# A change to a kernel

A Trainium2 kernel in Tile for eight cores. Each change is traced through the code before it is run; then its result is given, and at the end why.

## The inputs

From the reference program:

~~~python
kernel_name = 'mk_flamingo_gated_d1_seqx_r2_3557a7'
~~~

The reference program's inputs, by name, type and shape, before any split over the cores:

~~~text
x: bfloat16 [16, 512, 512]
ctx_1024: bfloat16 [16, 512, 512]
g_xattn: bfloat16 [1]
g_ffn: bfloat16 [1]
L0_xattn_Wq: bfloat16 [512, 1024]
L0_xattn_Wk: bfloat16 [512, 1024]
L0_xattn_Wv: bfloat16 [512, 1024]
L0_xattn_Wo: bfloat16 [1024, 512]
L0_ffn_W_r: bfloat16 [512, 512]
L0_ffn_W_k: bfloat16 [512, 512]
L0_ffn_W_v: bfloat16 [512, 512]
L0_ffn_mu_r: bfloat16 [512]
L0_ffn_mu_k: bfloat16 [512]
~~~

## The kernel

This version passes the check below.

~~~python
from concourse import mybir
import concourse.bass as bass
from concourse.libnrt import PhysicalAddress, get_dma_mask_from_physical, logical_to_physical_core_id
F32 = mybir.dt.float32
BF = mybir.dt.bfloat16
I32 = mybir.dt.int32
AF = mybir.ActivationFunctionType
ALU = mybir.AluOpType
B = 2
S = 512
D = 512
H = 16
NP = 8
VW = 66
EPS = 1e-5
CLAMP = 60.0
def input_shard_spec():
    ax = ("core_a", "core_b", "hbm")
    return {"x": (ax, None, None), "ctx_1024": (ax, None, None)}
def kernel(tc, ins, outs):
    nc = tc.nc
    out = outs[0]
    x_d, c_d = ins["x"], ins["ctx_1024"]
    groups = [list(range(8))]
    with (
        tc.sbuf_pool(name="const", bufs=1) as cst,
        tc.sbuf_pool(name="work", bufs=2) as wk,
        tc.sbuf_pool(name="recv", bufs=1) as rp,
        tc.psum_pool(name="ps_s", bufs=2) as ps_s,
        tc.psum_pool(name="ps_m", bufs=2) as ps_m,
        tc.psum_pool(name="ps_o", bufs=1) as ps_o,
        tc.psum_pool(name="ps_t", bufs=1) as ps_t,
    ):
        x_sb = [cst.tile([128, 4, D], BF, name=f"x{b}") for b in range(B)]
        c_sb = [wk.tile([128, 4, D], BF, name="raw", bufs=3) for b in range(B)]
        wq = cst.tile([128, 4, 1024], BF, name="wq")
        wk_ = cst.tile([128, 4, 1024], BF, name="wk_")
        wv = cst.tile([128, 4, 1024], BF, name="wv")
        wo = cst.tile([128, 8, D], BF, name="wo")
        wfrT = cst.tile([128, 4, D], BF, name="wfrT")
        wfkT = cst.tile([128, 4, D], BF, name="wfkT")
        wfvT = cst.tile([128, 4, D], BF, name="wfvT")
        def load_act(dst, src, b, lo=0, hi=4):
            nc.sync.dma_start(out=dst[:, lo:hi, :],
                              in_=src[b].rearrange("(t p) d -> p t d", p=128)[:, lo:hi, :])
        def load_w(dst, name, lo=None, hi=None):
            src = ins[name].rearrange("(c p) n -> p c n", p=128)
            if lo is None:
                nc.sync.dma_start(out=dst[:], in_=src)
            else:
                nc.sync.dma_start(out=dst[:, :, lo:hi], in_=src[:, :, lo:hi])
        load_act(c_sb[0], c_d, 0, 0, 2)
        load_act(c_sb[0], c_d, 0, 2, 4)
        load_act(x_sb[0], x_d, 0)
        load_w(wk_, "L0_xattn_Wk", 0, 512)
        load_w(wq, "L0_xattn_Wq", 0, 512)
        load_w(wv, "L0_xattn_Wv", 0, 512)
        load_w(wk_, "L0_xattn_Wk", 512, 1024)
        load_w(wq, "L0_xattn_Wq", 512, 1024)
        load_w(wv, "L0_xattn_Wv", 512, 1024)
        mu = cst.tile([128, 2, 4], BF, name="mu")
        g_raw = cst.tile([128, 2], BF, name="g_raw")
        wfk = wk.tile([128, 4, D], BF, name="raw", bufs=3)
        load_w(wfk, "L0_ffn_W_k")
        load_act(c_sb[1], c_d, 1)
        load_act(x_sb[1], x_d, 1)
        load_w(wo, "L0_xattn_Wo")
        nc.sync.dma_start(out=mu[:, 0, :], in_=ins["L0_ffn_mu_r"].rearrange("(c p) -> p c", p=128))
        nc.sync.dma_start(out=mu[:, 1, :], in_=ins["L0_ffn_mu_k"].rearrange("(c p) -> p c", p=128))
        nc.sync.dma_start(out=g_raw[:, 0:1], in_=ins["g_xattn"][:].partition_broadcast(128))
        nc.sync.dma_start(out=g_raw[:, 1:2], in_=ins["g_ffn"][:].partition_broadcast(128))
        wfr = wk.tile([128, 4, D], BF, name="raw", bufs=3)
        load_w(wfr, "L0_ffn_W_r")
        wfv = wk.tile([128, 4, D], BF, name="raw", bufs=3)
        load_w(wfv, "L0_ffn_W_v")
        ident = cst.tile([128, 128], BF, name="ident")
        nc.gpsimd.memset(ident[:], 1.0)
        nc.gpsimd.affine_select(ident[:], ident[:], [[-1, 128]], ALU.is_equal, 0.0,
                                base=0, channel_multiplier=1)
        vaug = [cst.tile([128, 4, H, VW], BF, name=f"vaug{b}") for b in range(B)]
        nc.gpsimd.memset(vaug[0][:, :, :, 64:66], 1.0)
        band = cst.tile([128, 2, 384], BF, name="band")
        nc.gpsimd.memset(band[:], 8.0 * CLAMP)
        for lo, sgn in ((0, -1), (256, 1)):
            blk = band[:, :, lo:lo + 128]
            nc.gpsimd.affine_select(blk, blk, [[0, 2], [sgn, 128]], ALU.is_ge, -16384.0,
                                    base=0, channel_multiplier=-sgn)
        nc.gpsimd.memset(vaug[1][:, :, :, 64:66], 1.0)
        every = [rp.tile([128, 7, D], BF, name=f"every{i}") for i in range(4)]
        for e in every:
            nc.gpsimd.memset(e[:].rearrange("p r d -> p (r d)").bitcast(F32), 0.0)
        muf = cst.tile([128, 2, 4], F32, name="muf")
        mub = cst.tile([128, 4, 128], BF, name="mub")
        gt = cst.tile([128, 2], F32, name="gt")
        rcs = cst.tile([128, 32, 4], F32, name="rcs")
        def small_consts():
            nc.vector.tensor_copy(muf[:], mu[:])
            nc.gpsimd.tensor_copy(mub[:], mu[:, 1, :].unsqueeze(2).to_broadcast([128, 4, 128]))
            nc.scalar.activation(gt[:], g_raw[:], AF.Tanh)
            nc.vector.tensor_scalar(gt[:, 1:2], gt[:, 1:2], 0.5, None, ALU.mult)
        def rstd_of(var, n):
            v = wk.tile([128, n], F32, name=f"nv{n}")
            nc.vector.tensor_scalar(v[:], var, EPS, None, ALU.add)
            y = wk.tile([128, n], F32, name=f"ny{n}", bufs=4)
            yi = y[:].bitcast(I32)
            nc.vector.tensor_scalar(yi, v[:].bitcast(I32), 1, None, ALU.logical_shift_right)
            nc.vector.tensor_scalar(yi, yi, -1.0, float(0x5F3759DF), ALU.mult, ALU.add)
            q = wk.tile([128, n], F32, name=f"nq{n}")
            for _ in range(2):
                if n == 1:
                    nc.vector.scalar_tensor_tensor(q[:], y[:], y[:], v[:], ALU.mult, ALU.mult)
                else:
                    nc.vector.tensor_tensor(q[:], y[:], y[:], ALU.mult)
                    nc.vector.tensor_tensor(q[:], q[:], v[:], ALU.mult)
                nc.vector.tensor_scalar(q[:], q[:], -0.5, 1.5, ALU.mult, ALU.add)
                nc.vector.tensor_tensor(y[:], y[:], q[:], ALU.mult)
            return y
        def transpose_block(dst, src, on_act=False):
            pt = ps_t.tile([128, 1024], BF, name="pt")
            for c in range(4):
                nc.tensor.transpose(pt[:, c * 128:(c + 1) * 128], src[:, c * 128:(c + 1) * 128], ident[:])
            res = pt[:, 0:512].rearrange("p (c t) -> p c t", c=4)
            if on_act:
                nc.scalar.activation(dst, res, AF.Copy)
            else:
                nc.vector.tensor_copy(dst, res)
        def stats(mv, src):
            st = wk.tile([128, 6], F32, name="st")
            nc.vector.bn_stats(st[:], src)
            nc.vector.bn_aggr(mv, st[:])
        cT = [None] * B
        xnT = [None] * B
        def prep_c(b, ts, on_act):
            if cT[b] is None:
                cT[b] = wk.tile([128, 4, S], BF, name="cT")
            for t in ts:
                transpose_block(cT[b][:, :, t * 128:(t + 1) * 128], c_sb[b][:, t, :], on_act)
        mv4 = {}
        def prep_x_stats(b):
            mv = wk.tile([128, 4, 2], F32, name="mv4")
            for t in range(4):
                stats(mv[:, t, :], x_sb[b][:, t, :])
            mv4[b] = (mv, rstd_of(mv[:, :, 1], 4))
        def prep_x(b, ts):
            if xnT[b] is None:
                xnT[b] = wk.tile([128, 4, S], BF, name="xnT")
            mv, rs = mv4[b]
            for t in ts:
                xn = wk.tile([128, D], BF, name="xn", bufs=2)
                nc.vector.tensor_scalar(xn[:], x_sb[b][:, t, :], mv[:, t, 0:1], rs[:, t:t + 1],
                                        ALU.subtract, ALU.mult)
                transpose_block(xnT[b][:, :, t * 128:(t + 1) * 128], xn[:], on_act=t % 2 == 1)
        def transpose_weight(raw, dst):
            for t in range(4):
                transpose_block(dst[:, :, t * 128:(t + 1) * 128], raw[:, t, :], on_act=t % 2 == 1)
        def proj_v(b, t, n):
            pm = ps_m.tile([128, 512], F32, name="pm")
            for c in range(4):
                nc.tensor.matmul(pm[:], lhsT=cT[b][:, c, t * 128:(t + 1) * 128],
                                 rhs=wv[:, c, n * 512:(n + 1) * 512], start=c == 0, stop=c == 3)
            nc.scalar.activation(vaug[b][:, t, n * 8:(n + 1) * 8, 0:64],
                                 pm[:].rearrange("p (h d) -> p h d", h=8), AF.Copy)
        kT, qT = {}, {}
        def proj(dst, nm, w, src, b, p):
            pm = ps_m.tile([128, 512], F32, name="pm")
            for c in range(4):
                nc.tensor.matmul(pm[:], lhsT=w[:, c, p * 128:(p + 1) * 128], rhs=src[b][:, c, :],
                                 start=c == 0, stop=c == 3)
            t = wk.tile([128, S], BF, name=nm, bufs=12)
            nc.scalar.activation(t[:], pm[:], AF.Copy)
            dst[b, p] = t
        def proj_k(b, p):
            proj(kT, "kT", wk_, cT, b, p)
        def proj_q(b, p):
            proj(qT, "qT", wq, xnT, b, p)
        def kblocks(i):
            return [j for j in (i - 1, i, i + 1) if 0 <= j < 4]
        def scores(b, i, p):
            js = kblocks(i)
            w = 128 * len(js)
            k, q = kT[b, p], qT[b, p]
            sp = ps_s.tile([128, 2, 512], F32, name="sp")
            for n, j in enumerate(js):
                for h in range(2):
                    nc.tensor.matmul(sp[:, h, n * 128:(n + 1) * 128],
                                     lhsT=k[64 * h:64 * h + 64, j * 128:(j + 1) * 128],
                                     rhs=q[64 * h:64 * h + 64, i * 128:(i + 1) * 128], start=True, stop=True)
            sc = wk.tile([128, 2, 384], F32, name="sc", bufs=3)
            off = 128 if i == 0 else 0
            PT = wk.tile([128, 2, 384], BF, name="PT", bufs=4)
            nc.vector.scalar_tensor_tensor(sc[:, :, 0:w], sp[:, :, 0:w], -8.0 * CLAMP,
                                           band[:, :, off:off + w], ALU.max, ALU.min)
            nc.scalar.activation(PT[:, :, 0:w], sc[:, :, 0:w], AF.Exp, scale=0.125)
            return PT
        ons, pos, ots = {}, {}, {}
        def attend(b, i, p, PT):
            js = kblocks(i)
            r = b * 4 + i
            if p == 0:
                ons[r] = wk.tile([128, 1024], BF, name="on", bufs=2)
            if p % 2 == 0:
                pos[r] = ps_o.tile([128, 4, 65], F32, name="po")
            po = pos[r]
            for h in range(2):
                for n, j in enumerate(js):
                    nc.tensor.matmul(po[:, 2 * (p % 2) + h, :], lhsT=PT[:, h, n * 128:(n + 1) * 128],
                                     rhs=vaug[b][:, j, 2 * p + h, 0:65],
                                     start=n == 0, stop=n == len(js) - 1)
            if p % 2:
                rc = rcs[:, r * 4 + p // 2, :].unsqueeze(2)
                nc.vector.reciprocal(rc, po[:, :, 64:65])
                g = p // 2
                nc.vector.tensor_tensor(ons[r][:, g * 256:(g + 1) * 256].rearrange("p (h d) -> p h d", h=4),
                                        po[:, :, 0:64], rc.to_broadcast([128, 4, 64]), ALU.mult)
            if p in (3, 7):
                if p == 3:
                    ots[r] = wk.tile([128, 8, 128], BF, name="ot", bufs=2)
                transpose_block(ots[r][:, p - 3:p + 1, :], ons[r][:, (p - 3) * 128:(p + 1) * 128])
        x1s = {}
        x2T = {}
        mixed = {}
        def out_proj(b, t):
            r = b * 4 + t
            pm = ps_m.tile([128, 512], F32, name="pm")
            for p in range(NP):
                nc.tensor.matmul(pm[:], lhsT=ots[r][:, p, :], rhs=wo[:, p, :],
                                 start=p == 0, stop=p == NP - 1)
            x1 = wk.tile([128, D], F32, name="x1", bufs=3)
            nc.vector.scalar_tensor_tensor(x1[:], pm[:], gt[:, 0:1], x_sb[b][:, t, :], ALU.mult, ALU.add)
            x1s[r] = x1
            mv = wk.tile([128, 2], F32, name="mv1", bufs=4)
            stats(mv[:], x1[:])
            rs = rstd_of(mv[:, 1:2], 1)
            nb = wk.tile([128, 1], F32, name="nb", bufs=4)
            nc.vector.scalar_tensor_tensor(nb[:], mv[:, 0:1], -1.0, rs[:], ALU.mult, ALU.mult)
            xn = wk.tile([128, D], BF, name="xn", bufs=2)
            nc.scalar.activation(xn[:], x1[:], AF.Identity, bias=nb[:], scale=rs[:])
            return xn
        def turn(b, t, xn):
            r = b * 4 + t
            x2 = wk.tile([128, 4, 130], BF, name="x2T", bufs=3)
            if t == 0:
                nc.gpsimd.memset(x2[:, :, 0:2], 0.0)
            else:
                nc.gpsimd.tensor_copy(x2[:, :, 0:2], x2T[r - 1][:, :, 128:130])
            transpose_block(x2[:, :, 2:130], xn[:], on_act=True)
            x2T[r] = x2
        def mix(b, t):
            r = b * 4 + t
            cur = x2T[r][:, :, 2:130]
            prv = x2T[r][:, :, 1:129]
            df = wk.tile([128, 4, 128], BF, name="df", bufs=2)
            nc.vector.tensor_tensor(df[:], cur, prv, ALU.subtract)
            xr = wk.tile([128, 4, 128], BF, name="xr", bufs=2)
            xk = wk.tile([128, 4, 128], BF, name="xk", bufs=2)
            nc.vector.tensor_tensor(xk[:], df[:], mub[:], ALU.mult)
            nc.vector.tensor_tensor(xk[:], xk[:], prv, ALU.add)
            for c in range(4):
                nc.gpsimd.tensor_scalar(xr[:, c, :], df[:, c, :], muf[:, 0, c:c + 1], None, ALU.mult)
            nc.gpsimd.tensor_tensor(xr[:], xr[:], prv, ALU.add)
            mixed[r] = (xr, xk)
        def ffn_k(b, t):
            xr, xk = mixed[b * 4 + t]
            pk = ps_m.tile([128, 512], F32, name="pm")
            for n in range(4):
                for c in range(4):
                    nc.tensor.matmul(pk[:, n * 128:(n + 1) * 128], lhsT=wfkT[:, c, n * 128:(n + 1) * 128],
                                     rhs=xk[:, c, :], start=c == 0, stop=c == 3)
            ka = wk.tile([128, 512], F32, name="ka", bufs=1)
            nc.scalar.activation(ka[:], pk[:], AF.Relu)
            ks = wk.tile([128, 512], BF, name="ks")
            nc.scalar.activation(ks[:], ka[:], AF.Square)
            return ks
        def ffn_r(b, t):
            xr, xk = mixed[b * 4 + t]
            pr = ps_m.tile([128, 512], F32, name="pm")
            for c in range(4):
                nc.tensor.matmul(pr[:], lhsT=xr[:, c, :], rhs=wfrT[:, c, :], start=c == 0, stop=c == 3)
            sg = wk.tile([128, D], F32, name="sg")
            nc.scalar.activation(sg[:], pr[:], AF.Tanh, scale=0.5)
            return sg
        def ffn_v(b, t, ks, sg):
            pv = ps_m.tile([128, 512], F32, name="pm")
            for c in range(4):
                nc.tensor.matmul(pv[:], lhsT=ks[:, c * 128:(c + 1) * 128], rhs=wfvT[:, c, :], start=c == 0, stop=c == 3)
            nc.vector.scalar_tensor_tensor(sg[:], sg[:], 1.0, pv[:], ALU.add, ALU.mult)
            y = wk.tile([128, D], BF, name="y")
            nc.vector.scalar_tensor_tensor(y[:], sg[:], gt[:, 1:2], x1s[b * 4 + t][:], ALU.mult, ALU.add)
            return y
        outv = out.rearrange("(r b) s d -> b s r d", r=8)
        def gather(cc, b, t, y):
            rows = slice(t * 128, (t + 1) * 128)
            nc.sync.dma_start(out=outv[b, rows, 0, :], in_=y[:])
            for arm in tc.SwitchCoreId([mybir.EngineType.Pool], n=256):
                first = arm.logical - arm.logical % 8
                phys = [logical_to_physical_core_id(first + r, arm.node_id_4, trn_type="TRN2") for r in range(8)]
                masks = [get_dma_mask_from_physical(p, phys[0]) for p in phys]
                r = arm.logical % 8
                if r:
                    to = PhysicalAddress.from_phys(phys[0])
                    cc.remote_dma(every[t][:, r - 1, :], y[:], remote_sem=cc.sems[t], pid=to.pnc,
                                  routing_id=to.rid, dma_engine_mask=masks[r])
                else:
                    if t == 0:
                        cc.wait_entry_barrier(synchronizes=[e[:] for e in every])
                    inc = sum(bin(m).count("1") for m in masks[1:])
                    cc.wait_inc(cc.sems[t], inc, acquire=[every[t][:]])
            nc.sync.dma_start(out=outv[b, rows, 1:8, :], in_=every[t][:])
        def post(b):
            with tc.collective(replica_groups=groups, shared_outs=[e[:] for e in every], sems=4,
                               stream=f"post{b}") as cc:
                for t in range(4):
                    while b * 4 + t not in done:
                        yield False
                    xn = out_proj(b, t)
                    yield True
                    yield True
                    turn(b, t, xn)
                    yield True
                    mix(b, t)
                    yield True
                    ks = ffn_k(b, t)
                    yield True
                    sg = ffn_r(b, t)
                    yield True
                    y = ffn_v(b, t, ks, sg)
                    gather(cc, b, t, y)
                    yield True
        done = set()
        def posts():
            yield from post(0)
            yield from post(1)
        units = [(r // 4, r % 4, p) for r in range(8) for p in range(NP)]
        before = {n: [] for n in range(64)}
        for p in range(NP):
            before[p] += [lambda p=p: proj_k(0, p), lambda p=p: proj_q(0, p)]
        before[2] += [lambda: proj_v(0, 0, 0), lambda: proj_v(0, 1, 0)]
        before[5] += [lambda: proj_v(0, 0, 1), lambda: proj_v(0, 1, 1)]
        before[8] += [small_consts, lambda: transpose_weight(wfk, wfkT)]
        before[9] += [lambda: proj_v(0, 2, 0), lambda: prep_c(1, (0, 1), False)]
        before[10] += [lambda: prep_c(1, (2, 3), False), lambda: prep_x_stats(1)]
        before[11] += [lambda: prep_x(1, (0, 1)), lambda: transpose_weight(wfr, wfrT)]
        before[12] += [lambda: prep_x(1, (2, 3)), lambda: proj_v(0, 2, 1)]
        before[13] += [lambda: transpose_weight(wfv, wfvT)]
        before[15] += [lambda: proj_v(0, 3, 0)]
        before[17] += [lambda: proj_v(0, 3, 1)]
        for p in range(4):
            before[19 + 3 * p] += [lambda p=p: proj_k(1, p)]
            before[20 + 3 * p] += [lambda p=p: proj_q(1, p)]
        for p in range(4, 8):
            before[32 + (p - 4)] += [lambda p=p: proj_k(1, p), lambda p=p: proj_q(1, p)]
        before[30] += [lambda: proj_v(1, 0, 0)]
        before[31] += [lambda: proj_v(1, 1, 0)]
        before[35] += [lambda: proj_v(1, 0, 1)]
        before[36] += [lambda: proj_v(1, 1, 1)]
        before[40] += [lambda: proj_v(1, 2, 0)]
        before[42] += [lambda: proj_v(1, 2, 1)]
        before[46] += [lambda: proj_v(1, 3, 0)]
        before[48] += [lambda: proj_v(1, 3, 1)]
        LA = 2
        prep_c(0, range(4), True)
        prep_x_stats(0)
        prep_x(0, range(4))
        back = posts()
        PTs = {}
        for n in range(64 + LA):
            if n < 64:
                for f in before[n]:
                    f()
                PTs[n] = scores(*units[n])
            m = n - LA
            if m >= 0:
                b, i, p = units[m]
                attend(b, i, p, PTs.pop(m))
                if p == 7:
                    done.add(b * 4 + i)
                next(back, None)
        for _ in back:
            pass
~~~

## The check

Each version is built for the chip and then run in the instruction-level simulator with its race detector on. The run must end, and the outputs must be finite and agree with the reference within bounds. A version can fail by a data race, a semaphore race, a deadlock, NaN or inf, wrong values, a read of memory that it has not written, or a refusal by the build. The simulator fills memory that was never written with NaN and refuses most reads of bytes that still belong to an earlier tile. Tile gives a tile its slot at its first write; tiles of one tag take their slots in the order in which the code first writes them, while other ready work may be reordered; a deadlock over slots is found when the kernel is built.

## Change 1, to the kernel above

~~~diff
--- before.py
+++ after.py
@@ -98,25 +98,21 @@
             nc.gpsimd.tensor_copy(mub[:], mu[:, 1, :].unsqueeze(2).to_broadcast([128, 4, 128]))
             nc.scalar.activation(gt[:], g_raw[:], AF.Tanh)
             nc.vector.tensor_scalar(gt[:, 1:2], gt[:, 1:2], 0.5, None, ALU.mult)
-        def rstd_of(var, n):
+        def rstd_of(eng, var, n):
             v = wk.tile([128, n], F32, name=f"nv{n}")
-            nc.vector.tensor_scalar(v[:], var, EPS, None, ALU.add)
+            eng.tensor_scalar(v[:], var, EPS, None, ALU.add)
             y = wk.tile([128, n], F32, name=f"ny{n}", bufs=4)
             yi = y[:].bitcast(I32)
-            nc.vector.tensor_scalar(yi, v[:].bitcast(I32), 1, None, ALU.logical_shift_right)
-            nc.vector.tensor_scalar(yi, yi, -1.0, float(0x5F3759DF), ALU.mult, ALU.add)
+            eng.tensor_scalar(yi, v[:].bitcast(I32), -0.5, float(0x5F3759DF), ALU.mult, ALU.add)
             q = wk.tile([128, n], F32, name=f"nq{n}")
             for _ in range(2):
-                if n == 1:
-                    nc.vector.scalar_tensor_tensor(q[:], y[:], y[:], v[:], ALU.mult, ALU.mult)
-                else:
-                    nc.vector.tensor_tensor(q[:], y[:], y[:], ALU.mult)
-                    nc.vector.tensor_tensor(q[:], q[:], v[:], ALU.mult)
-                nc.vector.tensor_scalar(q[:], q[:], -0.5, 1.5, ALU.mult, ALU.add)
-                nc.vector.tensor_tensor(y[:], y[:], q[:], ALU.mult)
+                eng.tensor_tensor(q[:], y[:], y[:], ALU.mult)
+                eng.tensor_tensor(q[:], q[:], v[:], ALU.mult)
+                eng.tensor_scalar(q[:], q[:], -0.5, 1.5, ALU.mult, ALU.add)
+                eng.tensor_tensor(y[:], y[:], q[:], ALU.mult)
             return y
         def transpose_block(dst, src, on_act=False):
-            pt = ps_t.tile([128, 1024], BF, name="pt")
+            pt = ps_t.tile([128, 512], BF, name="pt")
             for c in range(4):
                 nc.tensor.transpose(pt[:, c * 128:(c + 1) * 128], src[:, c * 128:(c + 1) * 128], ident[:])
             res = pt[:, 0:512].rearrange("p (c t) -> p c t", c=4)
@@ -136,11 +132,11 @@
             for t in ts:
                 transpose_block(cT[b][:, :, t * 128:(t + 1) * 128], c_sb[b][:, t, :], on_act)
         mv4 = {}
-        def prep_x_stats(b):
+        def prep_x_stats(b, eng):
             mv = wk.tile([128, 4, 2], F32, name="mv4")
             for t in range(4):
                 stats(mv[:, t, :], x_sb[b][:, t, :])
-            mv4[b] = (mv, rstd_of(mv[:, :, 1], 4))
+            mv4[b] = (mv, rstd_of(eng, mv[:, :, 1], 4))
         def prep_x(b, ts):
             if xnT[b] is None:
                 xnT[b] = wk.tile([128, 4, S], BF, name="xnT")
@@ -187,9 +183,12 @@
                                      rhs=q[64 * h:64 * h + 64, i * 128:(i + 1) * 128], start=True, stop=True)
             sc = wk.tile([128, 2, 384], F32, name="sc", bufs=3)
             off = 128 if i == 0 else 0
-            PT = wk.tile([128, 2, 384], BF, name="PT", bufs=4)
             nc.vector.scalar_tensor_tensor(sc[:, :, 0:w], sp[:, :, 0:w], -8.0 * CLAMP,
                                            band[:, :, off:off + w], ALU.max, ALU.min)
+            return sc
+        def expo(b, i, p, sc):
+            w = 128 * len(kblocks(i))
+            PT = wk.tile([128, 2, 384], BF, name="PT", bufs=4)
             nc.scalar.activation(PT[:, :, 0:w], sc[:, :, 0:w], AF.Exp, scale=0.125)
             return PT
         ons, pos, ots = {}, {}, {}
@@ -212,38 +211,49 @@
                 g = p // 2
                 nc.vector.tensor_tensor(ons[r][:, g * 256:(g + 1) * 256].rearrange("p (h d) -> p h d", h=4),
                                         po[:, :, 0:64], rc.to_broadcast([128, 4, 64]), ALU.mult)
-            if p in (3, 7):
-                if p == 3:
-                    ots[r] = wk.tile([128, 8, 128], BF, name="ot", bufs=2)
-                transpose_block(ots[r][:, p - 3:p + 1, :], ons[r][:, (p - 3) * 128:(p + 1) * 128])
+        def flip_on(r, half):
+            if half == 0:
+                ots[r] = wk.tile([128, 8, 128], BF, name="ot", bufs=2)
+            transpose_block(ots[r][:, 4 * half:4 * half + 4, :], ons[r][:, 512 * half:512 * half + 512])
         x1s = {}
         x2T = {}
-        mixed = {}
+        mixed, kss, sgs = {}, {}, {}
         def out_proj(b, t):
             r = b * 4 + t
             pm = ps_m.tile([128, 512], F32, name="pm")
             for p in range(NP):
                 nc.tensor.matmul(pm[:], lhsT=ots[r][:, p, :], rhs=wo[:, p, :],
                                  start=p == 0, stop=p == NP - 1)
+            pms[r] = pm
+        pms, xns = {}, {}
+        def norm2(b, t):
+            r = b * 4 + t
             x1 = wk.tile([128, D], F32, name="x1", bufs=3)
-            nc.vector.scalar_tensor_tensor(x1[:], pm[:], gt[:, 0:1], x_sb[b][:, t, :], ALU.mult, ALU.add)
+            nc.vector.scalar_tensor_tensor(x1[:], pms.pop(r)[:], gt[:, 0:1], x_sb[b][:, t, :], ALU.mult, ALU.add)
             x1s[r] = x1
+            st = wk.tile([128, 6], F32, name="st")
+            nc.vector.bn_stats(st[:], x1[:])
             mv = wk.tile([128, 2], F32, name="mv1", bufs=4)
-            stats(mv[:], x1[:])
-            rs = rstd_of(mv[:, 1:2], 1)
+            nc.vector.bn_aggr(mv[:], st[:])
+            rs = rstd_of(nc.gpsimd, mv[:, 1:2], 1)
             nb = wk.tile([128, 1], F32, name="nb", bufs=4)
-            nc.vector.scalar_tensor_tensor(nb[:], mv[:, 0:1], -1.0, rs[:], ALU.mult, ALU.mult)
+            nc.gpsimd.tensor_tensor(nb[:], mv[:, 0:1], rs[:], ALU.mult)
+            nc.gpsimd.tensor_scalar(nb[:], nb[:], -1.0, None, ALU.mult)
+            xns[r] = (rs, nb)
+        def apply2(b, t):
+            r = b * 4 + t
+            rs, nb = xns[r]
             xn = wk.tile([128, D], BF, name="xn", bufs=2)
-            nc.scalar.activation(xn[:], x1[:], AF.Identity, bias=nb[:], scale=rs[:])
-            return xn
-        def turn(b, t, xn):
+            nc.scalar.activation(xn[:], x1s[r][:], AF.Identity, bias=nb[:], scale=rs[:])
+            xns[r] = xn
+        def turn(b, t):
             r = b * 4 + t
             x2 = wk.tile([128, 4, 130], BF, name="x2T", bufs=3)
             if t == 0:
                 nc.gpsimd.memset(x2[:, :, 0:2], 0.0)
             else:
                 nc.gpsimd.tensor_copy(x2[:, :, 0:2], x2T[r - 1][:, :, 128:130])
-            transpose_block(x2[:, :, 2:130], xn[:], on_act=True)
+            transpose_block(x2[:, :, 2:130], xns.pop(r)[:], on_act=True)
             x2T[r] = x2
         def mix(b, t):
             r = b * 4 + t
@@ -270,7 +280,7 @@
             nc.scalar.activation(ka[:], pk[:], AF.Relu)
             ks = wk.tile([128, 512], BF, name="ks")
             nc.scalar.activation(ks[:], ka[:], AF.Square)
-            return ks
+            kss[b * 4 + t] = ks
         def ffn_r(b, t):
             xr, xk = mixed[b * 4 + t]
             pr = ps_m.tile([128, 512], F32, name="pm")
@@ -278,11 +288,15 @@
                 nc.tensor.matmul(pr[:], lhsT=xr[:, c, :], rhs=wfrT[:, c, :], start=c == 0, stop=c == 3)
             sg = wk.tile([128, D], F32, name="sg")
             nc.scalar.activation(sg[:], pr[:], AF.Tanh, scale=0.5)
-            return sg
-        def ffn_v(b, t, ks, sg):
+            sgs[b * 4 + t] = sg
+        def ffn_v(b, t):
+            ks = kss.pop(b * 4 + t)
             pv = ps_m.tile([128, 512], F32, name="pm")
             for c in range(4):
                 nc.tensor.matmul(pv[:], lhsT=ks[:, c * 128:(c + 1) * 128], rhs=wfvT[:, c, :], start=c == 0, stop=c == 3)
+            pms[b * 4 + t] = pv
+        def finish(b, t):
+            sg, pv = sgs.pop(b * 4 + t), pms.pop(b * 4 + t)
             nc.vector.scalar_tensor_tensor(sg[:], sg[:], 1.0, pv[:], ALU.add, ALU.mult)
             y = wk.tile([128, D], BF, name="y")
             nc.vector.scalar_tensor_tensor(y[:], sg[:], gt[:, 1:2], x1s[b * 4 + t][:], ALU.mult, ALU.add)
@@ -306,74 +320,70 @@
                     inc = sum(bin(m).count("1") for m in masks[1:])
                     cc.wait_inc(cc.sems[t], inc, acquire=[every[t][:]])
             nc.sync.dma_start(out=outv[b, rows, 1:8, :], in_=every[t][:])
-        def post(b):
-            with tc.collective(replica_groups=groups, shared_outs=[e[:] for e in every], sems=4,
-                               stream=f"post{b}") as cc:
-                for t in range(4):
-                    while b * 4 + t not in done:
-                        yield False
-                    xn = out_proj(b, t)
-                    yield True
-                    yield True
-                    turn(b, t, xn)
-                    yield True
-                    mix(b, t)
-                    yield True
-                    ks = ffn_k(b, t)
-                    yield True
-                    sg = ffn_r(b, t)
-                    yield True
-                    y = ffn_v(b, t, ks, sg)
-                    gather(cc, b, t, y)
-                    yield True
-        done = set()
-        def posts():
-            yield from post(0)
-            yield from post(1)
+        def gathers():
+            for b in range(B):
+                with tc.collective(replica_groups=groups, shared_outs=[e[:] for e in every], sems=4,
+                                   stream=f"post{b}") as cc:
+                    for t in range(4):
+                        yield
+                        gather(cc, b, t, finish(b, t))
+            yield
+        gath = gathers()
+        next(gath)
+        NU = 64
         units = [(r // 4, r % 4, p) for r in range(8) for p in range(NP)]
-        before = {n: [] for n in range(64)}
+        A, Z = {}, {}
+        def put(where, n, *fs):
+            where.setdefault(n, []).extend(fs)
+        L = lambda f, *a: (lambda: f(*a))
+        for p in range(1, NP):
+            put(Z, p - 1, L(proj_k, 0, p), L(proj_q, 0, p))
+        put(Z, 0, L(proj_v, 0, 0, 0))
+        put(Z, 1, L(proj_v, 0, 1, 0))
+        put(Z, 3, L(proj_v, 0, 0, 1))
+        put(Z, 4, L(proj_v, 0, 1, 1))
+        put(Z, 5, small_consts, L(prep_x_stats, 1, nc.gpsimd))
+        for k, f in enumerate((L(proj_v, 0, 2, 0), L(prep_c, 1, (0, 1), True), L(prep_x, 1, (0,)),
+                               L(proj_v, 0, 2, 1), L(prep_c, 1, (2, 3), True), L(transpose_weight, wfk, wfkT),
+                               L(proj_v, 0, 3, 0), L(transpose_weight, wfr, wfrT), L(proj_v, 0, 3, 1),
+                               L(transpose_weight, wfv, wfvT), L(prep_x, 1, (1,)), L(prep_x, 1, (2,)),
+                               L(prep_x, 1, (3,)))):
+            put(Z, 7 + k, f)
         for p in range(NP):
-            before[p] += [lambda p=p: proj_k(0, p), lambda p=p: proj_q(0, p)]
-        before[2] += [lambda: proj_v(0, 0, 0), lambda: proj_v(0, 1, 0)]
-        before[5] += [lambda: proj_v(0, 0, 1), lambda: proj_v(0, 1, 1)]
-        before[8] += [small_consts, lambda: transpose_weight(wfk, wfkT)]
-        before[9] += [lambda: proj_v(0, 2, 0), lambda: prep_c(1, (0, 1), False)]
-        before[10] += [lambda: prep_c(1, (2, 3), False), lambda: prep_x_stats(1)]
-        before[11] += [lambda: prep_x(1, (0, 1)), lambda: transpose_weight(wfr, wfrT)]
-        before[12] += [lambda: prep_x(1, (2, 3)), lambda: proj_v(0, 2, 1)]
-        before[13] += [lambda: transpose_weight(wfv, wfvT)]
-        before[15] += [lambda: proj_v(0, 3, 0)]
-        before[17] += [lambda: proj_v(0, 3, 1)]
-        for p in range(4):
-            before[19 + 3 * p] += [lambda p=p: proj_k(1, p)]
-            before[20 + 3 * p] += [lambda p=p: proj_q(1, p)]
-        for p in range(4, 8):
-            before[32 + (p - 4)] += [lambda p=p: proj_k(1, p), lambda p=p: proj_q(1, p)]
-        before[30] += [lambda: proj_v(1, 0, 0)]
-        before[31] += [lambda: proj_v(1, 1, 0)]
-        before[35] += [lambda: proj_v(1, 0, 1)]
-        before[36] += [lambda: proj_v(1, 1, 1)]
-        before[40] += [lambda: proj_v(1, 2, 0)]
-        before[42] += [lambda: proj_v(1, 2, 1)]
-        before[46] += [lambda: proj_v(1, 3, 0)]
-        before[48] += [lambda: proj_v(1, 3, 1)]
-        LA = 2
-        prep_c(0, range(4), True)
-        prep_x_stats(0)
-        prep_x(0, range(4))
-        back = posts()
-        PTs = {}
-        for n in range(64 + LA):
-            if n < 64:
-                for f in before[n]:
+            put(Z, 21 + 2 * p, L(proj_k, 1, p))
+            put(Z, 22 + 2 * p, L(proj_q, 1, p))
+        put(Z, 31, L(proj_v, 1, 0, 0))
+        put(Z, 32, L(proj_v, 1, 1, 0))
+        put(Z, 36, L(proj_v, 1, 0, 1))
+        put(Z, 37, L(proj_v, 1, 1, 1))
+        put(Z, 39, L(proj_v, 1, 2, 0))
+        put(Z, 41, L(proj_v, 1, 2, 1))
+        put(Z, 46, L(proj_v, 1, 3, 0))
+        put(Z, 48, L(proj_v, 1, 3, 1))
+        for r in range(8):
+            b, t = r // 4, r % 4
+            n = 8 * r
+            for off, f in ((6, L(flip_on, r, 0)), (10, L(flip_on, r, 1)), (11, L(out_proj, b, t)),
+                           (12, L(norm2, b, t)), (13, L(apply2, b, t)), (14, L(turn, b, t)),
+                           (15, L(mix, b, t)), (16, L(ffn_k, b, t)), (17, L(ffn_r, b, t)),
+                           (18, L(ffn_v, b, t)), (19, lambda: next(gath))):
+                put(A, n + off, f)
+        E = mybir.EngineType
+        with tc.manual_schedule(engines={E.PE, E.Activation, E.DVE, E.Pool}):
+            prep_c(0, range(4), True)
+            prep_x_stats(0, nc.vector)
+            proj_k(0, 0)
+            prep_x(0, range(4))
+            proj_q(0, 0)
+            scs, PTs = {}, {}
+            for n in range(max(A) + 1):
+                if 1 <= n <= NU:
+                    PTs[n - 1] = expo(*units[n - 1], scs.pop(n - 1))
+                if n < NU:
+                    scs[n] = scores(*units[n])
+                for f in A.get(n, ()):
                     f()
-                PTs[n] = scores(*units[n])
-            m = n - LA
-            if m >= 0:
-                b, i, p = units[m]
-                attend(b, i, p, PTs.pop(m))
-                if p == 7:
-                    done.add(b * 4 + i)
-                next(back, None)
-        for _ in back:
-            pass
+                if 2 <= n < NU + 2:
+                    attend(*units[n - 2], PTs.pop(n - 2))
+                for f in Z.get(n, ()):
+                    f()
~~~

### Trace

1. The diff, in order.
 - `rstd_of` takes an engine; shift, negate and add become one `tensor_scalar` with -0.5 on I32 bits; the n == 1 special case goes (tags nv, ny, nq).
 - `pt` shrinks from 1024 to 512 BF16 columns.
 - `prep_x_stats` takes an engine.
 - `scores` stops at `sc`; the new `expo` writes `PT`.
 - `flip_on` takes the `ot` transposes out of `attend`.
 - `out_proj` leaves its `pm` in `pms`; `norm2`, `apply2` and `turn` follow, partly on Pool.
 - `ffn_k`, `ffn_r` and `ffn_v` store into dicts; `finish` reads `pv` later.
 - `post` and `posts` become the generator `gathers`; the tables `A` and `Z` and `tc.manual_schedule` on four engines replace `before`.

2. Arithmetic of the seed. `eng.tensor_scalar(yi, v[:].bitcast(I32), -0.5, float(0x5F3759DF), ALU.mult, ALU.add)`: does it need a shift first? The Trainium skill (DVE scalar operands) says an immediate is fp32 whatever the other dtype, and the ALU is fp32. For v = 1 the bits are 1065353216; times -0.5 plus 1597463007 is about 1064786399, rounded to a multiple of 64. That moves the seed by roughly 1e-5 relative, and two Newton steps absorb it. The old code also lost low bits in fp32. Values stand.

3. Pool operands. `rstd_of(nc.gpsimd, mv[:, 1:2], 1)`, the two `nb` operations and `prep_x_stats(1, nc.gpsimd)` read only `mv`, `v`, `y`, `q`, `rs`, all in SBUF. The GPSIMD page denies Pool PSUM only, and puts the ordinary elementwise path in fp32. Pool after Pool touches the same partitions, each core its own 16, and Tile adds semaphores. `scalar_tensor_tensor` is no longer used there. `nb` = -(mean·rs), as before.

4. PSUM. `sp` is 2·512·4 = 4096 bytes, two banks, times 2 = 4; `pm` 2; `po` 4·65·4 = 1040 bytes, 1; `pt` 1024 bytes padded to 1. Eight banks in total. The transposes write columns 0 to 511, and `res` reads `pt[:, 0:512]`: exactly what was written.

5. Producers for batch 0. Before the loop: cT[0], stats, `proj_k(0, 0)`, xnT[0], `proj_q(0, 0)`. At n = 0 `scores` reads pair 0. Z[0] makes pair 1 for n = 1, and Z[6] makes pair 7 for n = 7. The attend of unit m falls at n = m + 2. Unit 0 at n = 2 wants V blocks 0 and 1, first half: Z[0], Z[1]. Unit 4 at n = 6 wants the second half: Z[3], Z[4]. Unit 8 at n = 10 wants block 2: Z[7]; unit 12 at n = 14: Z[10]. Unit 16 at n = 18 wants block 3: Z[13]; unit 20 at n = 22: Z[15]. All earlier.

6. Producers for batch 1. cT[1] is filled at Z[8] and Z[11]. xnT[1] is filled at Z[9], Z[17], Z[18], Z[19]. K pairs come at 21 + 2p and Q pairs at 22 + 2p, so pair 0 is ready at 22 for n = 32 and pair 7 at 36 for n = 39. V blocks: attend of unit 32 at n = 34 needs Z[31], Z[32]; unit 36 at n = 38 needs Z[36], Z[37]; unit 40 at 42 needs Z[39]; unit 44 at 46 needs Z[41]; unit 48 at 50 needs Z[46]; unit 52 at 54 needs Z[48]. Good.

7. Slots of kT and qT, 12 each. Batch 0 takes 8 and pairs (1, 0) to (1, 3) take 4. `proj_k(1, 4)` at Z[29] replaces kT[0, 0], last read by unit 24 at n = 24; `proj_k(1, 7)` at Z[35] replaces kT[0, 3], last read at 27. Releases come earlier in program order.

8. The `pm` tag, 2 slots, is the sharpest question: `out_proj` now holds a bank from 8r + 11 to `norm2` at 8r + 12, and `ffn_v` from 8r + 18 to `finish` at 8r + 19. Could PE, in fixed order, need that slot before the DVE read is emitted? The DVE read sits behind the next `scores` on DVE, which waits for PE, so under strict rotation a second and third `pm` in one holding step could close a cycle. Holding steps and their Z work:
 - 11: `prep_c`, no `pm`; 18 and 19: `prep_x`, none.
 - 26: `proj_q(1, 2)`, one; 27: `proj_k(1, 3)`, one.
 - 34: `proj_q(1, 6)`, one; 35: `proj_k(1, 7)`, one.
 - 42, 43, 50, 51 and later: none.
 
 At n = 27 the list A holds r = 1's `next(gath)` before r = 2's `out_proj`, since r is the outer loop, so `finish` frees its bank first. At most two are live, even under strict rotation. No cycle.

9. Other held tags. `xn` (2): `apply2` at 8r + 13, `turn` at 8r + 14; the `prep_x` users at 9, 17, 18, 19 drain at once. `sc` (3) lives one step and `PT` (4) one step. `on` (2): block r is made at 8r + 2, flipped at 8r + 6 and 8r + 10, replaced at 8r + 18. `ot` (2): 8r + 6 to 8r + 11. `x1` (3): 8r + 12 to 8r + 19. `x2T` (3): 8r + 14 to the next `turn` at 8r + 22. `sg` and `ks` (2) end at 8r + 19 or sooner. Each release precedes the reuse.

10. Does `flip_on` run too early? Half 0 needs pairs 0 to 3; pair 3's `attend` is at 8r + 5, before A[8r + 6]. Half 1 needs pair 7 at 8r + 9, before A[8r + 10]. The last is unit 63 at n = 65, flip at 66, `finish` at 75 = max(A), and the range covers 75.

11. The "raw" tag. First writes go c_sb[0], wfk, c_sb[1], wfr, wfv. wfr follows `prep_c(0)`; wfv follows wfk's transposes at Z[12] or c_sb[1]'s at Z[11]. wfr is read at Z[14] and wfv at Z[16]. The loads sit on SP, which is outside the manual set, so nothing in the printed code makes them precede the releases they wait for.

12. The generator. The first `next` opens post0 and stops. Calls at 19, 27, 35, 43 run t = 0 to 3; the fourth closes post0 and opens post1. Calls at 51 to 75 run the rest, and the eighth closes post1. Remote writes, counts per `cc.sems[t]` and the entry barrier are unchanged. Can Pool order now lock the cores? Rank 0's `wait_inc` needs only peers' sends of the same t; those peers need nothing from rank 0's later Pool work. How the builder nests a collective with a manual schedule is not printed; no fault follows from the lines.

13. Small constants are emitted at Z[5]; `gt` is first read at n = 12, `mub` and `muf` at 15. The wfk, wfr and wfv transposes precede `ffn_k` at 16, `ffn_r` at 17 and `ffn_v` at 18.

14. Weighing: no read lacks its writer and no slot wait points forward. The riskiest access is the `pm` bank held over a step; the single projection in Z[26], Z[27], Z[34], Z[35] and the order of A[27] close it. The forecast is a pass, with some doubt left for the collective inside the manual schedule.

Verdict before the run: it passes the check (chance of passing: 80 in 100).

### Result

The version passed the check.

## Why change 1 passed

A near version read memory that it had not written, or went out of bounds:

~~~text
concourse.bass_interp.WorkerFailure: Worker process crashed during simulation: 1 (exit code 1), 2 (exit code 1), 3 (exit code 1), 4 (exit code 1), 5 (exit code 1), 6 (exit code 1), 7 (exit code 1), 8 (exit code 1)
Worker 1 raised RuntimeError: Attempt to read data for sbuf tensor wfvT_125 (id: 16) accessed memory that's uninitialized
(The other workers' errors are in this exception's `raised`, and on stderr.)
~~~

From that version to this one:

~~~diff
--- before.py
+++ after.py
@@ -345,8 +345,8 @@
         put(Z, 5, small_consts, L(prep_x_stats, 1, nc.gpsimd))
         for k, f in enumerate((L(proj_v, 0, 2, 0), L(prep_c, 1, (0, 1), True), L(prep_x, 1, (0,)),
-                               L(proj_v, 0, 2, 1), L(prep_c, 1, (2, 3), True), L(prep_x, 1, (1,)),
-                               L(transpose_weight, wfk, wfkT), L(proj_v, 0, 3, 0),
-                               L(prep_x, 1, (2,)), L(transpose_weight, wfr, wfrT), L(proj_v, 0, 3, 1),
-                               L(prep_x, 1, (3,)), L(transpose_weight, wfv, wfvT))):
+                               L(proj_v, 0, 2, 1), L(prep_c, 1, (2, 3), True), L(transpose_weight, wfk, wfkT),
+                               L(proj_v, 0, 3, 0), L(transpose_weight, wfr, wfrT), L(proj_v, 0, 3, 1),
+                               L(transpose_weight, wfv, wfvT), L(prep_x, 1, (1,)), L(prep_x, 1, (2,)),
+                               L(prep_x, 1, (3,)))):
             put(Z, 7 + k, f)
         for p in range(NP):
~~~

The change moves most producers into the tables `A` and `Z`, so the sharpest place is a consumer whose table index comes before its producer's. For `wfvT` the consumer is `ffn_v`, put in `A` at 8r + 18, so first at n = 18. In each trip the `A` list runs before the `Z` list.

In this version `L(transpose_weight, wfv, wfvT)` is item k = 9 of the tuple, and `put(Z, 7 + k, f)` sets it at n = 16, two trips before `ffn_v`. In the near version it is the last item, k = 12, so it falls at n = 19. There `ffn_v(0, 0)` is written before any line that fills `wfvT`, and Tile has no earlier write to order the read behind. The message names exactly that tensor: `sbuf tensor wfvT_125`, uninitialized. The rule comes from the message and the check: a matmul's read of a tile, as here, needs a write earlier in program order.

The other two weights were already early enough there: `wfkT` at n = 13 against `ffn_k` at 16, `wfrT` at 16 against `ffn_r` at 17. The `prep_x` calls moved later, to 17, 18 and 19, which breaks no read: `xnT[1]` is first read by `proj_q(1, 0)` at Z[22].

The trace in hindsight. The forecast was right. Step 13 decided it: it sets the `wfv` transposes before `ffn_v` at 18, and step 11 has the index, "wfr is read at Z[14] and wfv at Z[16]". The closing step ranked the held `pm` bank as riskiest instead; the run settles that no deadlock came of it.

Step 8's count stands: Z[26], Z[27], Z[34] and Z[35] each hold one projection, and trips that it leaves out, such as 12 to 17 and 20 to 25, hold no `pm` bank over to the next trip. Step 3's "read only `mv`, `v`, `y`, `q`, `rs`" is short by one name: the second `nb` operation reads `nb` itself, which is also in SBUF, so its conclusion stands. 

Step 12 left the nesting of the collective inside `tc.manual_schedule` open as not printed; the pass settles it for the simulator, not for a chip.

To carry over. When work is moved into tables indexed by trip, compute for each buffer the producer's and the first consumer's trip, with the order of the lists inside a trip, since a read written before its only write has nothing to wait for.
